# A change to a kernel

A Trainium2 kernel in raw Bass for eight cores. Each change is traced through the code before it is run; then its result is given, and at the end why.

## The inputs

From the reference program:

~~~python
kernel_name = 'mk_seq_postln_d1_jaxref_1024_9d717e'
def setup_inputs(seed: int = 0):
    np.random.seed(seed)
    _w = jnp.asarray
    def _L0_attn_setup():
        import jax, jax.numpy as jnp
        import numpy as np
        import math
        NUM_RFS = 1024
        DIM = 1024
        OUT_DIM = 1024
        B, S = (4, 2048)
        def _rfs(xw, ab, AB, gs):
            dot_products = jnp.einsum('...d,rd->...r', xw, ab[:, None] * gs)
            correction = (0.5 * jnp.sum(xw * xw, axis=-1))[..., None] * (ab * ab)
            return 1.0 / math.sqrt(NUM_RFS) * AB * jnp.exp(dot_products - correction)
        key = jax.random.key(seed)
        k1, k2, k3, k4 = jax.random.split(key, 4)
        x = jax.random.normal(k1, (B, S, DIM), dtype=jnp.float32) * 0.03
        input_weights = jax.random.normal(k2, (OUT_DIM, DIM), dtype=jnp.float32) * 0.03
        xis = jax.random.uniform(k3, (NUM_RFS,), dtype=jnp.float32) * 0.5
        proj_matrix = jax.random.normal(k4, (NUM_RFS, DIM), dtype=jnp.float32)
        return {'x': x, 'input_weights': input_weights, 'xis': xis, 'proj_matrix': proj_matrix}
    _L0_attn_in = _L0_attn_setup()
    def _L0_ffn_setup():
        import jax, jax.numpy as jnp
        import numpy as np
        DIM = 1024
        HIDDEN = 3072
        SCALE = 1.0 / 127.0
        def _dequant(w_int, dtype):
            return w_int.astype(dtype) * jnp.asarray(SCALE, dtype)
        key = jax.random.key(seed)
        k_x, k_g, k_u, k_d = jax.random.split(key, 4)
        x = jax.random.normal(k_x, (4, 2048, DIM), dtype=jnp.float32)
        w_gate = jax.random.randint(k_g, (HIDDEN, DIM), -127, 128, dtype=jnp.int32)
        w_up = jax.random.randint(k_u, (HIDDEN, DIM), -127, 128, dtype=jnp.int32)
        w_down = jax.random.randint(k_d, (DIM, HIDDEN), -127, 128, dtype=jnp.int32)
        return {'x': x, 'w_gate': w_gate, 'w_up': w_up, 'w_down': w_down}
    _L0_ffn_in = _L0_ffn_setup()
    _d = {
        "L0_attn_x": _L0_attn_in["x"],
        "L0_attn_input_weights": _L0_attn_in["input_weights"],
        "L0_attn_xis": _L0_attn_in["xis"],
        "L0_attn_proj_matrix": _L0_attn_in["proj_matrix"],
        "L0_ffn_w_gate": _L0_ffn_in["w_gate"],
        "L0_ffn_w_up": _L0_ffn_in["w_up"],
        "L0_ffn_w_down": _L0_ffn_in["w_down"],
    }
    _x0 = _d["L0_attn_x"]
    _d["L0_attn_x"] = jax.random.normal(jax.random.fold_in(jax.random.key(seed), 1), (2, 8192, 1024), dtype=_x0.dtype)
    del _x0
    return _d
~~~

## The kernel

This version passes the check below. Lines that stand in the diff are not repeated here, as marked.

~~~python
import math
import numpy as np
import ml_dtypes
import concourse.bass as bass
import concourse.mybir as mybir
from concourse.bass_utils import run_bass_kernel_spmd
F32 = mybir.dt.float32
BF16 = mybir.dt.bfloat16
I8 = mybir.dt.int8
AF = mybir.ActivationFunctionType
OP = mybir.AluOpType
NCORES = 8
D = 1024
H = 3072
T = 2048
TILE = 512
NT = T // TILE
NM = T // 128
DK = D // 128
RC = D // 128
HC = H // 128
HP = HC // 2
LN32 = math.log(32.0)
KB = 1024
SLOT = 7 * 1024
A_BLOCK = {1: 4, 2: 5, 3: 0, 4: 1, 5: 6, 6: 3, 7: 2}
B_BLOCK = {1: 4, 2: 0, 3: 2, 4: 3, 5: 1, 6: 6, 7: 5}
SBUF0 = 16512
ENGINES = ("sync", "gpsimd", "vector", "scalar", "tensor")
class Prog:
    def __init__(self, nc):
        self.nc = nc
        self.q = {e: [] for e in ENGINES}
        self.sem = {}
        self.count = {}
        self.waited = {}
    def counter(self, name):
        if name not in self.sem:
            self.sem[name] = self.nc.alloc_semaphore(name)
            self.count[name] = 0
        return self.sem[name]
    def wait(self, eng, *tokens):
        for tok in tokens:
            if tok is None:
                continue
            name, val = tok
            if self.waited.get((eng, name), 0) >= val:
                continue
            self.waited[eng, name] = val
            self.q[eng].append(lambda e, h=self.sem[name], v=val: e.wait_ge(h, v))
    def run(self, eng, fn, *tokens):
        self.wait(eng, *tokens)
        self.q[eng].append(fn)
    def mark(self, eng, fn, *tokens, by=1, name=None):
        self.wait(eng, *tokens)
        name = name or "s_" + eng
        h = self.counter(name)
        self.count[name] += by
        self.q[eng].append(lambda e: fn(e).then_inc(h, by))
        return name, self.count[name]
    def dma(self, eng, name, dst, src, *tokens):
        return self.mark(eng, lambda e: e.dma_start(dst, src), *tokens, by=16, name=name)
def build_nc():
    nc = bass.Bass("TRN2", target_bir_lowering=False)
    xfm_h = nc.dram_tensor("xfm", [128, NT * 4096], F32, kind="ExternalInput")
    xtok_h = nc.dram_tensor("xtok", [T, D], F32, kind="ExternalInput")
    projT_h = nc.dram_tensor("projT", [128, 8192], F32, kind="ExternalInput")
    iwT_h = nc.dram_tensor("iwT", [128, 8192], F32, kind="ExternalInput")
    wgu_h = nc.dram_tensor("wgu", [128, HC * 2048], I8, kind="ExternalInput")
    wd_h = nc.dram_tensor("wd", [128, HC * 1024], I8, kind="ExternalInput")
    t_hbm = nc.dram_tensor("t_hbm", [128, 7, 6144], BF16, kind="Internal")
    x1_hbm = nc.dram_tensor("x1_hbm", [T, D], BF16, kind="Internal")
    xisc_h = nc.dram_tensor("xisc", [128, DK], F32, kind="ExternalInput")
    out_h = nc.dram_tensor("out", [T, D], F32, kind="ExternalOutput")
    p = Prog(nc)
    def at(name, kb, cols, dt):
# ... lines 77 to 83 stand in the diff
    lnst2 = at("lnst2", 1.375, 8 * 16, F32)
    proj = at("proj", 2, 8192, BF16)
    iw = at("iw", 18, 8192, BF16)
    xf = at("xf", 34, NT * 4096, BF16)
# ... lines 88 to 101 stand in the diff
    hact = at("hact", 58, HC * 2048, BF16)
# ... lines 103 to 108 stand in the diff
    xres = at("xres", 190, 8 * 1024, BF16)
    junk2 = at("junk2", 206, 512, BF16)
    P = nc.alloc_psum_tensor("P", [128, 8 * 512], F32)
    def bank(b, n=1):
        return P[:, b * 512:(b + n) * 512]
# ... lines 114 to 120 stand in the diff
    ld_x, ld_pj, ld_iw = {}, {}, {}
    def load_x(t, k):
        o = t * 4096 + k * 1024
        ld_x[t, k] = load(f"ld_x{t}{k}", xf[:, o:o + 1024], xfm_h[:, o:o + 1024])
    def load_pj(g, k):
        o = g * 4096 + k * 1024
        ld_pj[g, k] = load(f"ld_pj{g}{k}", proj[:, o:o + 1024], projT_h[:, o:o + 1024])
    for k in range(4):
        load_x(0, k)
        load_pj(0, k)
    t_ident = p.mark("gpsimd", lambda e: e.affine_select(
        ident[:, :], identsrc[:, :], [[-1, 128]], OP.is_equal, 0.0, base=0, channel_multiplier=1), t_src)
    for k in range(4):
# ... lines 134 to 171 stand in the diff
        s = n % 2
        ld_ring[n] = load(f"ld_ring{s}", ring[:, s * SLOT:s * SLOT + 4096],
                          wgu_h[:, ORDER[n] * 4096:(ORDER[n] + 1) * 4096], *tokens)
    def ring_sums(n, w):
        w_sum[n, w] = sums(lambda i: slot_block(n % 2, i, w * 512, w * 512 + 512), (ld_ring[n],), ["gpsimd"] * 5)
    ld_xt = {}
# ... lines 178 to 235 stand in the diff
    t_exp = {}
    def evict_exp(ps, sb, t_s, rc, width, out, t_mm):
        s = arg_n[0] % 2
        arg_n[0] += 1
        a = arg[:, s * 1024:s * 1024 + width]
        t_arg = p.mark("vector", lambda e: e.scalar_tensor_tensor(
            a, sb, xisc[:, rc:rc + 1], ps, OP.mult, OP.add), t_mm, t_s, t_xis, arg_used.get(s))
        t_out = p.mark("scalar", lambda e: e.activation(
            out, a, AF.Exp, bias=biasx[:, rc:rc + 1], scale=xisc[:, rc:rc + 1]), t_arg, t_bias)
        arg_used[s] = t_out
        return t_arg, t_out
    def feat_mm(rc, dk, t, b, g):
        lhsT = proj[:, g * 4096 + dk * 512 + (rc % 4) * 128:g * 4096 + dk * 512 + (rc % 4) * 128 + 128]
        rhs = xf[:, t * 4096 + dk * 512:t * 4096 + (dk + 1) * 512]
        fn = lambda e: e.matmul(bank(b), lhsT, rhs, start=(dk == 0), stop=(dk == DK - 1))
        w = (ld_x[t, dk // 2], ld_pj[g, dk // 2], freed[b] if dk == 0 else None)
        if dk == DK - 1:
            return p.mark("tensor", fn, *w)
        p.run("tensor", fn, *w)
        return None
    def feat_unit(t, g, mid=None):
        b0 = 4 * (unit[0] % 2)
        unit[0] += 1
        toks = {}
        for dk in range(DK):
            if dk == 6 and mid is not None:
                mid((b0 + 7) % 8)
            for j in range(4):
                toks[j] = feat_mm(4 * g + j, dk, t, b0 + j, g)
        return b0, toks
    def feat_evict(t, g, b0, toks):
        for j in range(4):
            rc = 4 * g + j
            o = (t % 2) * 512
            freed[b0 + j], t_exp[t, rc] = evict_exp(
                bank(b0 + j), sbc[:, o:o + 512], s_ready[t], rc, 512,
                fe[:, t * 4096 + rc * 512:t * 4096 + (rc + 1) * 512], toks[j])
            sbc_used[t] = freed[b0 + j]
    t_wexp = {}
    def w_mm(rc, dk, oh, b):
        lhsT = proj[:, (rc // 4) * 4096 + dk * 512 + (rc % 4) * 128:(rc // 4) * 4096 + dk * 512 + (rc % 4) * 128 + 128]
        rhs = iw[:, dk * 1024 + oh * 512:dk * 1024 + (oh + 1) * 512]
        fn = lambda e: e.matmul(bank(b), lhsT, rhs, start=(dk == 0), stop=(dk == DK - 1))
        w = (ld_iw[dk // 2], freed[b] if dk == 0 else None)
        if dk == DK - 1:
            return p.mark("tensor", fn, *w)
        p.run("tensor", fn, *w)
        return None
    def w_unit(n, mid=None):
        b0 = 4 * (unit[0] % 2)
        unit[0] += 1
        toks = {}
        for dk in range(DK):
            for j in range(2):
                for oh in range(2):
                    toks[j] = w_mm(2 * n + j, dk, oh, b0 + 2 * j + oh)
        if mid is not None:
            mid((b0 + 4) % 8 + 2)
        return b0, toks
    sw_ready = [None]
    def w_evict(n, b0, toks):
        for j in range(2):
            rc = 2 * n + j
# ... lines 299 to 342 stand in the diff
    feat_evict(3, 1, *u)
    t_mm1 = ("s_tensor", p.count["s_tensor"])
    ln_done = {}
    def ln_stats(n, z, t_z):
        c = 8 * (n % 8)
        col = lambda j: lnst[:, c + j:c + j + 1]
        t_m = p.mark("vector", lambda e: e.tensor_scalar_mul(col(1), col(0), -1.0 / D), t_z)
        t_m2 = p.mark("vector", lambda e: e.scalar_tensor_tensor(
            col(2), col(1), -1.0, col(1), OP.mult, OP.mult), t_m)
        t_v = p.mark("vector", lambda e: e.tensor_scalar_add(col(3), col(2), 1e-5), t_m2)
        t_s = p.mark("scalar", lambda e: e.activation(junk[:, :], z, AF.Square, accum_out=col(4)), t_z)
        t_l = p.mark("scalar", lambda e: e.activation(
            col(5), col(4), AF.Ln, bias=col(3), scale=1.0 / D), t_v, t_s)
        t_r = p.mark("scalar", lambda e: e.activation(col(6), col(5), AF.Exp, scale=-0.5), t_l)
        return col(1), col(6), t_r
    def attn_mm(i, oh, rc, b):
        t, m = divmod(i, 4)
        lhsT = fe[:, t * 4096 + rc * 512 + m * 128:t * 4096 + rc * 512 + (m + 1) * 128]
        rhs = wt[:, rc * 1024 + oh * 512:rc * 1024 + (oh + 1) * 512]
        fn = lambda e: e.matmul(bank(b), lhsT, rhs, start=(rc == 0), stop=(rc == RC - 1))
        w = (t_exp[t, rc], t_wexp[rc], freed[b] if rc == 0 else None)
        if rc == RC - 1 and oh == 1:
            return p.mark("tensor", fn, *w)
# ... lines 366 to 373 stand in the diff
        s = i % 3
        z = z1[:, s * 1024:(s + 1) * 1024]
        xt = xtok[:, (i % 4) * 1024:(i % 4 + 1) * 1024]
        c = 8 * (i % 8)
        t_z = p.mark("vector", lambda e: e.scalar_tensor_tensor(
            z, bank(b0, 2), 1.0, xt, OP.mult, OP.add, accum_out=lnst[:, c:c + 1]),
            tok, ld_xt[i], ln1.get(i - 3))
        freed[b0] = freed[b0 + 1] = t_z
        z1_read[i] = t_z
# ... lines 383 to 388 stand in the diff
        st_x1[i] = p.dma("sync", f"st_x1{i % 4}", x1_hbm[i * 128:(i + 1) * 128, :], x1k[:, o:o + 1024], ln1[i])
    t_x1t, turned, st_x1 = {}, {}, {}
    def turn(i, b):
        t, m = divmod(i, 4)
        pt = bank(b).bitcast(BF16)
        for dk in range(DK):
            fn = lambda e, dk=dk: e.transpose(
                pt[:, dk * 128:(dk + 1) * 128], x1k[:, (i % 4) * 1024 + dk * 128:(i % 4) * 1024 + (dk + 1) * 128], ident[:, :])
            if dk == DK - 1:
                tok = p.mark("tensor", fn)
            else:
                p.run("tensor", fn, ln1[i], t_ident, freed[b] if dk == 0 else None)
        turned[i] = tok
        dst = x1t[:, t * 4096:(t + 1) * 4096].rearrange("p (dk n) -> p dk n", dk=DK)[:, :, m * 128:(m + 1) * 128]
        src = pt.rearrange("p (dk n) -> p dk n", dk=DK)
        t_x1t[i] = freed[b] = p.mark("scalar", lambda e: e.activation(dst, src, AF.Copy), tok, t_mm1)
    x_op = {}
    def x_block(pr, i):
        if i < 4:
            row, col = ((0, 0), (1, 1), (0, 1), (1, 0))[i]
            o = (2 * pr + col) * 4096 + row * 2048
# ... lines 410 to 426 stand in the diff
    def hslot(s, half, tile):
        o = s * 4096 + half * 2048 + tile * 512
        return hact[:, o:o + 512]
    def product(k, n, pr, w, b, start, stop, *tokens):
        i, j = A_BLOCK[k], B_BLOCK[k]
        for dk in range(4):
            lhsT = slot_block(n % 2, i, w * 512 + dk * 128, w * 512 + (dk + 1) * 128)
            rhs = x_block(pr, j)[:, dk * 512:(dk + 1) * 512]
            fn = lambda e, dk=dk, lhsT=lhsT, rhs=rhs: e.matmul(
                bank(b), lhsT, rhs, start=(start and dk == 0), stop=(stop and dk == 3),
                skip_group_check=not start)
            if dk == 3:
                return p.mark("tensor", fn)
            p.run("tensor", fn, *w_sum[n, w][i], *x_op[pr][j], *tokens)
    def gate_up(u, n, pr, w):
        s = ORDER[n]
        bB, bC, bA, bZ = range(4 * w, 4 * w + 4)
        sc = 1.0 if w == 0 else 1.0 / 16129.0
        par = w * 2 + u % 2
        eb = ebuf[:, par * 512:(par + 1) * 512]
        wb = wbuf[:, par * 512:(par + 1) * 512]
        t4 = product(4, n, pr, w, bB, True, True, freed[bB])
        c4 = p.mark("scalar", lambda e: e.activation(eb, bank(bB), AF.Copy, scale=sc), t4, eb_free.get(par))
        t5 = product(5, n, pr, w, bC, True, True, freed[bC])
        e1 = p.mark("vector", lambda e: e.scalar_tensor_tensor(eb, bank(bC), -sc, eb, OP.mult, OP.add), t5, c4)
        t1 = product(1, n, pr, w, bA, True, True, freed[bA])
        e2 = p.mark("vector", lambda e: e.scalar_tensor_tensor(eb, bank(bA), sc, eb, OP.mult, OP.add), t1, e1)
        t6 = product(6, n, pr, w, bZ, True, True, freed[bZ])
        w1 = p.mark("vector", lambda e: e.scalar_tensor_tensor(
            wb, bank(bZ), sc, eb, OP.mult, OP.add), t6, e2, wb_free.get(par))
        freed[bZ] = w1
        t2 = product(2, n, pr, w, bB, False, True, c4)
        t3 = product(3, n, pr, w, bC, False, True, e1)
        t7 = product(7, n, pr, w, bA, True, True, e2)
        unit_pe[u] = t7
        h = {(i, j): hslot(s, i, 2 * pr + j) for i in range(2) for j in range(2)}
        late = (ln1[NM - 1],) + (tuple(st_x1[i] for i in range(NM - 4, NM)) + (turned[NM - 1],) if s == 0 else ())
        if w == 0:
            def silu(i, j, src, *tokens):
                return p.mark("scalar", lambda e: e.activation(h[i, j], src, AF.Silu, scale=1.0 / 127.0), *tokens)
            g21 = silu(1, 0, bank(bB), t2, *late)
            w2 = p.mark("vector", lambda e: e.scalar_tensor_tensor(wb, bank(bC), sc, wb, OP.mult, OP.add), t3, w1)
            g12 = silu(0, 1, bank(bC), t3, w2)
            w3 = p.mark("vector", lambda e: e.scalar_tensor_tensor(
                wb, bank(bB), -sc, wb, OP.mult, OP.add), t2, g21, w2)
            e3 = p.mark("vector", lambda e: e.scalar_tensor_tensor(eb, bank(bA), sc, eb, OP.mult, OP.add), t7, w1)
            wb_free[par] = silu(1, 1, wb, w3)
            eb_free[par] = silu(0, 0, eb, e3)
            freed[bB], freed[bC], freed[bA] = w3, g12, e3
            t_h[u] = eb_free[par]
            return
        sg = t_h[u]
        def mult(i, j, b, *tokens):
            return p.mark("vector", lambda e: e.scalar_tensor_tensor(
                h[i, j], bank(b), sc, h[i, j], OP.mult, OP.mult), sg, *tokens)
        h21 = mult(1, 0, bB, t2)
        w2 = p.mark("vector", lambda e: e.scalar_tensor_tensor(wb, bank(bC), sc, wb, OP.mult, OP.add), t3, w1)
        w3 = p.mark("vector", lambda e: e.scalar_tensor_tensor(wb, bank(bB), -sc, wb, OP.mult, OP.add), t2, w2)
        h12 = mult(0, 1, bC, t3)
        e3 = p.mark("vector", lambda e: e.scalar_tensor_tensor(eb, bank(bA), sc, eb, OP.mult, OP.add), t7, w1)
        wb_free[par] = p.mark("gpsimd", lambda e: e.tensor_tensor(h[1, 1], wb, h[1, 1], OP.mult), w3, sg)
        eb_free[par] = p.mark("gpsimd", lambda e: e.tensor_tensor(h[0, 0], eb, h[0, 0], OP.mult), e3, sg)
        freed[bB], freed[bC], freed[bA] = w3, h12, e3
        t_h[u] = (e3, eb_free[par])
    units = [(0, 0), (1, 0), (0, 1), (1, 1)] + [(n, pr) for n in range(2, HP) for pr in range(2)]
    for u, (n, pr) in enumerate(units):
# ... lines 493 to 506 stand in the diff
    def load_t(i):
# ... lines 508 to 515 stand in the diff
        o = ((1 - row) * 4096 if row else 0) + m * 1024
        o = row * 4096 + m * 1024
# ... lines 518 to 524 stand in the diff
        load_xr(0, 1, m)
    load_t(0)
    load_t(1)
    for m in range(4):
        load_xr(0, 0, m)
    load_t(2)
    s_op = {}
    s_used = {}
    def h_block(pr, i):
        row, col = ((0, 0), (1, 1), (0, 1), (1, 0))[i]
        return hact[:, :].rearrange("p (s h t n) -> p s h t n", s=HP, h=2, t=4)[:, :, col, 2 * pr + row, :]
    def s_sum(pr, o):
        i, j, op = {6: (0, 2, OP.add), 4: (0, 1, OP.add), 5: (3, 1, OP.add),
                    3: (3, 0, OP.subtract), 2: (2, 1, OP.subtract)}[o]
        if o < 4:
            dst = h_block(pr, o)
            behind = s_op[pr, {3: 5, 2: 6}[o]]
        else:
            b = o % 2 if o != 4 else 1
            b = {6: 0, 4: 1, 5: 0}[o]
            dst = sbuf[b][:, :].rearrange("p (s n) -> p s n", s=HP)
            behind = s_used.get(b) or unit_pe[last]
        a, c = h_block(pr, i), h_block(pr, j)
        s_op[pr, o] = p.mark("vector", lambda e: e.tensor_tensor(dst, a, c, op), behind, *h_done[pr])
    h_done = {0: t_h[last - 1], 1: t_h[last]}
    def s_view(pr, o):
        if o < 4:
            return h_block(pr, o)
        return sbuf[{6: 0, 4: 1, 5: 0}[o]][:, :].rearrange("p (s n) -> p s n", s=HP)
    def zq(row, col, m):
        o = m * 2048 + row * 1024 + col * 512
        return zd[:, o:o + 512]
    st_out = {}
    part = {}
    def lcol(row, m, j):
        c = 16 * (4 * row + m) + j
        return lnst2[:, c:c + 1]
    junk_used = [None]
    def square_half(row, col, m, tok):
        junk_used[0] = p.mark("scalar", lambda e: e.activation(
            junk2[:, :], zq(row, col, m), AF.Square, accum_out=lcol(row, m, 2 + col)), tok, junk_used[0])
        return junk_used[0]
    def norm_out(pr, row, m, t_a, t_early, early, late):
        col = lambda j: lcol(row, m, j)
        t_e = p.mark("vector", lambda e: e.tensor_scalar(
            col(4), col(2 + early), 1.0 / D, 1e-5, OP.mult, OP.add), t_early)
        t_q = square_half(row, late, m, t_a)
        t_m = p.mark("vector", lambda e: e.tensor_scalar(col(5), col(0), col(1), 1.0 / D, OP.add, OP.mult), t_a)
        t_n = p.mark("vector", lambda e: e.tensor_scalar(col(6), col(0), col(1), -1.0 / D, OP.add, OP.mult), t_a)
        t_v = p.mark("vector", lambda e: e.scalar_tensor_tensor(
            col(7), col(6), col(5), col(4), OP.mult, OP.add), t_n, t_e)
        t_l = p.mark("scalar", lambda e: e.activation(
            col(8), col(2 + late), AF.Ln, bias=col(7), scale=1.0 / D), t_v, t_q)
        t_r = p.mark("scalar", lambda e: e.activation(col(9), col(8), AF.Exp, scale=-0.5), t_l)
        z = zd[:, m * 2048 + row * 1024:m * 2048 + (row + 1) * 1024]
        t_o = p.mark("vector", lambda e: e.tensor_scalar(z, z, col(6), col(9), OP.add, OP.mult), t_r)
        i = 8 * pr + 4 * row + m
        st_out[pr, row, m] = p.dma("sync", f"st{row}{m}", out_h[i * 128:(i + 1) * 128, :], z, t_o)
    def add(out, b, sc, other, acc, *tokens):
        if acc is None:
            return p.mark("vector", lambda e: e.scalar_tensor_tensor(
                out, bank(b), sc, other, OP.mult, OP.add), *tokens)
        return p.mark("vector", lambda e: e.scalar_tensor_tensor(
            out, bank(b), sc, other, OP.mult, OP.add, accum_out=acc), *tokens)
    def pool(out, a, c, op, *tokens):
        return p.mark("gpsimd", lambda e: e.tensor_tensor(out, a, c, op), *tokens)
    zt = {}
    def down_evict(pr, k, m, b, tok):
        z11, z12, z21, z22 = zq(0, 0, m), zq(0, 1, m), zq(1, 0, m), zq(1, 1, m)
        x0, x1 = xr(0, m), xr(1, m)
        if k == 4:
            zt[m] = {21: add(z21, b, 1.0, x1[:, 0:512], None, tok, ld_xr[pr, 1, m], st_out.get((pr - 1, 1, m)))}
            freed[b] = zt[m][21]
            return
        q = zt[m]
        if k == 5:
            q[12] = add(z12, b, 1.0, x0[:, 512:1024], None, tok, ld_xr[pr, 0, m], st_out.get((pr - 1, 0, m)))
            q[11] = add(z11, b, -1.0, z21, None, q[21])
            freed[b] = q[11]
        elif k == 1:
            q[11] = freed[b] = add(z11, b, 1.0, z11, None, tok, q[11])
        elif k == 3:
            q[12] = freed[b] = add(z12, b, 1.0, z12, lcol(0, m, 1), tok, q[12])
            q["q12"] = square_half(0, 1, m, q[12])
            q[22] = pool(z22, z11, z12, OP.add, q[11], q[12])
            t = pool(z11, z11, x0[:, 0:512], OP.add, q[22])
            q[11] = pool(z11, z11, x1[:, 0:512], OP.subtract, t)
            t = pool(z22, z22, x0[:, 512:1024], OP.subtract, q[22])
            q[22] = xr_done[pr, m] = pool(z22, z22, x1[:, 512:1024], OP.add, t)
        elif k == 7:
            q[11] = freed[b] = add(z11, b, 1.0, z11, lcol(0, m, 0), tok, q[11])
            norm_out(pr, 0, m, q[11], q["q12"], 1, 0)
        elif k == 2:
            q[21] = freed[b] = add(z21, b, 1.0, z21, lcol(1, m, 0), tok, q[21])
            q["q21"] = square_half(1, 0, m, q[21])
            q[22] = pool(z22, z22, z21, OP.subtract, q[22], q[21])
        else:
            q[22] = freed[b] = add(z22, b, 1.0, z22, lcol(1, m, 1), tok, q[22])
            norm_out(pr, 1, m, q[22], q["q21"], 0, 1)
    def down(i):
        pr, k = i // 7, SEQ[i % 7]
        o = A_BLOCK[k]
        ready = s_op[pr, o] if o > 1 else None
        view = s_view(pr, o)
        t_b = tbuf[i % 3]
        for m in range(4):
            b = (4 * i + m) % 8
            for s in range(HP):
                lhsT = view[:, s, m * 128:(m + 1) * 128]
                rhs = t_b[:, s * 512:(s + 1) * 512]
                fn = lambda e, lhsT=lhsT, rhs=rhs, s=s, b=b: e.matmul(
                    bank(b), lhsT, rhs, start=(s == 0), stop=(s == HP - 1))
                if s == HP - 1:
                    tok = p.mark("tensor", fn)
                elif s == 0:
                    p.run("tensor", fn, ld_t[i], ready, *h_done[pr], freed[b])
                else:
                    p.run("tensor", fn)
            down_evict(pr, k, m, b, tok)
        t_pe[i] = tok
        if o in (6, 4, 5):
            s_used[{6: 0, 4: 1, 5: 0}[o]] = tok
        if i + 3 < 14:
            load_t(i + 3)
    s_sum(0, 6)
    for i in range(14):
        pr, k = i // 7, SEQ[i % 7]
        down(i)
        if k == 4:
            s_sum(pr, 4)
        elif k == 5:
            s_sum(pr, 2)
        elif k == 1:
            s_sum(pr, 5)
        elif k == 3:
            s_sum(pr, 3)
        elif k == 2 and pr == 0:
            s_sum(1, 6)
            for m in range(4):
                load_xr(1, 1, m)
                load_xr(1, 0, m)
    p.wait("sync", *st_out.values())
    with nc.Block() as block:
        @block.sync
        def _(e):
            for f in p.q["sync"]:
                f(e)
        @block.gpsimd
        def _(e):
            for f in p.q["gpsimd"]:
                f(e)
        @block.vector
        def _(e):
            for f in p.q["vector"]:
                f(e)
        @block.scalar
        def _(e):
            for f in p.q["scalar"]:
                f(e)
        @block.tensor
        def _(e):
            for f in p.q["tensor"]:
                f(e)
    return nc
_NC_CACHE = None
def _get_nc():
    global _NC_CACHE
    if _NC_CACHE is None:
        _NC_CACHE = build_nc()
    return _NC_CACHE
def kernel(L0_attn_x, L0_attn_input_weights, L0_attn_xis, L0_attn_proj_matrix,
           L0_ffn_w_gate, L0_ffn_w_up, L0_ffn_w_down):
    x = np.asarray(L0_attn_x, dtype=np.float32)
    iw = np.asarray(L0_attn_input_weights, dtype=np.float32)
    xis = np.asarray(L0_attn_xis, dtype=np.float32)
    proj = np.asarray(L0_attn_proj_matrix, dtype=np.float32)
    wg = np.asarray(L0_ffn_w_gate, dtype=np.int32)
    wu = np.asarray(L0_ffn_w_up, dtype=np.int32)
    wd = np.asarray(L0_ffn_w_down, dtype=np.int32)
    def pack(mT, nchunk):
        f = mT.shape[1]
        return np.ascontiguousarray(
            mT.reshape(nchunk, 128, f).transpose(1, 0, 2).reshape(128, nchunk * f))
    xr = x.reshape(16384, D)
    xfmT = xr.T
    projT = np.ascontiguousarray(
        proj.T.reshape(DK, 128, 2, 512).transpose(1, 2, 0, 3).reshape(128, 8192))
    iwT = pack(np.ascontiguousarray(iw.T), DK)
    quads = ((0, 0), (1, 1), (0, 1), (1, 0))
# ... lines 714 to 722 stand in the diff
        xfc = xfmT[:, c * T:(c + 1) * T].reshape(DK, 128, NT, TILE)
        xfc = np.ascontiguousarray(
            xfc.transpose(1, 2, 0, 3).reshape(128, NT * 4096))
        in_maps.append(dict(
            xfm=xfc, xtok=np.ascontiguousarray(xr[c * T:(c + 1) * T]),
            projT=projT, iwT=iwT, wgu=wgu, wd=wdT, xisc=xisc))
    nc = _get_nc()
    res = run_bass_kernel_spmd(nc, in_maps, core_ids=list(range(NCORES)))
    out = np.concatenate([res.results[c]["out"] for c in range(NCORES)], axis=0)
    return out.reshape(2, 8192, D)
~~~

## The check

Each version is built for the chip and then run in the instruction-level simulator with its race detector on. The run must end, and the outputs must be finite and agree with the reference within bounds. A version can fail by a data race, a semaphore race, a deadlock, NaN or inf, wrong values, a read of memory that it has not written, or a refusal by the build. The simulator fills memory that was never written with NaN and refuses most reads of bytes that still belong to an earlier tile.

## Change 1, to the kernel above

~~~diff
--- before.py
+++ after.py
@@ -77,7 +77,7 @@
         return nc.alloc_sbuf_tensor_at(name, [128, cols], dt, offset=SBUF0 + int(kb * KB))
     ident = at("ident", 0, 128, BF16)
     identsrc = at("identsrc", 0.25, 128, BF16)
-    ones32 = at("ones32", 0.5, 128, F32)
+    mhalf = at("mhalf", 0.5, 128, BF16)
     xisc = at("xisc_sb", 1, DK, F32)
     biasx = at("biasx", 1.0625, DK, F32)
     lnst = at("lnst", 1.125, 8 * 8, F32)
@@ -88,14 +88,13 @@
     wt = at("wt", 66, 8192, BF16)
     fe = at("fe", 82, NT * 4096, BF16)
     xtok = at("xtok_sb", 114, 4 * 1024, F32)
-    sqw = at("sqw", 114, 7 * 1024, F32)
+    sqw = at("sqw", 114, 8192, BF16)
     z1 = at("z1", 130, 3 * 1024, F32)
-    sbc = at("sbc", 142, 2 * 512, F32)
+    sqx = at("sqx", 130, 2 * 4096, BF16)
     swbc = at("swbc", 146, 1024, F32)
-    sq = at("sq", 182, 2 * 1024, F32)
-    acc = at("acc", 190, 1024, F32)
-    arg = at("arg", 194, 2 * 1024, F32)
-    junk = at("junk", 202, 1024, BF16)
+    sbc = at("sbc", 150, 2 * 512, F32)
+    arg = at("arg", 182, 2 * 1024, F32)
+    junk = at("junk", 196, 1024, BF16)
     x1k = at("x1k", 58, 4 * 1024, BF16)
     x1t = at("x1t", 2, NT * 4096, BF16)
     xsum = at("xsum", 34, 2 * 3 * 2048, BF16)
@@ -103,6 +102,7 @@
     ring = at("ring", 154, 2 * SLOT, BF16)
     ebuf = at("ebuf", 182, 4 * 512, F32)
     wbuf = at("wbuf", 190, 4 * 512, F32)
+    stage5 = at("stage5", 198, 7 * 512, BF16)
     zd = at("zd", 2, 8 * 1024, F32)
     tbuf = [at(f"tbuf{i}", kb, 6144, BF16) for i, kb in enumerate((154, 34, 178))]
     sbuf = [at(f"sbuf{i}", kb, 6144, BF16) for i, kb in enumerate((46, 166))]
@@ -114,7 +114,7 @@
     freed = {b: None for b in range(8)}
     t_xis = p.dma("sync", "ld_xis", xisc[:, :], xisc_h[:, :])
     t_src = p.mark("vector", lambda e: e.memset(identsrc[:, :], 1.0))
-    t_ones = p.mark("vector", lambda e: e.memset(ones32[:, :], 1.0))
+    t_half = p.mark("vector", lambda e: e.memset(mhalf[:, :], -0.5))
     t_bias = p.mark("vector", lambda e: e.tensor_scalar_add(biasx[:, :], xisc[:, :], -LN32), t_xis)
     def load(name, dst, src, *tokens):
         return p.dma("gpsimd", name, dst, src, *tokens)
@@ -134,38 +134,41 @@
         load_pj(1, k)
     def sums(view, toks, plan):
         out = {0: toks, 1: toks}
-        todo = ((6, 0, 2, OP.add), (4, 0, 1, OP.add), (3, 3, 0, OP.subtract), (5, 3, 1, OP.add), (2, 2, 1, OP.subtract))
-        todo = [todo[i] for i in (0, 1, 3, 2, 4)]
-        for (o, i, j, op), eng in zip(todo, plan):
-            behind = {3: out.get(5), 2: out.get(6)}.get(o, ())
-            out[o] = (p.mark(eng, lambda e, o=o, i=i, j=j, op=op: e.tensor_tensor(
-                view(o), view(i), view(j), op), *toks, *behind),)
+        for o, eng in zip((6, 4, 5, 3, 2), plan):
+            one_sum(out, o, view, toks, eng)
         return out
+    def one_sum(out, o, view, toks, eng):
+        i, j, op = {6: (0, 2, OP.add), 4: (0, 1, OP.add), 5: (3, 1, OP.add),
+                    3: (3, 0, OP.subtract), 2: (2, 1, OP.subtract)}[o]
+        behind = {3: out.get(5), 2: out.get(6)}.get(o, ())
+        out[o] = (p.mark(eng, lambda e: e.tensor_tensor(view(o), view(i), view(j), op), *toks, *behind),)
     def slot_block(s, i, lo=0, hi=1024):
         return ring[:, s * SLOT + i * 1024 + lo:s * SLOT + i * 1024 + hi]
-    ld_stage, st_stage = {}, {}
-    def stage_load(c):
-        s = c % 2
-        ld_stage[c] = load(f"ld_stage{s}", ring[:, s * SLOT:s * SLOT + 4096],
-                           wd_h[:, c * 4096:(c + 1) * 4096], st_stage.get(c - 2))
-    def stage_sums(c):
-        s = c % 2
-        done = sums(lambda i: slot_block(s, i), (ld_stage[c],), ["gpsimd"] * 5)
-        st_stage[c] = p.dma(
-            "gpsimd", f"st_stage{s}", t_hbm[:, :, c * 1024:(c + 1) * 1024],
-            ring[:, s * SLOT:(s + 1) * SLOT].rearrange("p (k n) -> p k n", k=7), *[done[o][0] for o in (6, 4, 5, 3, 2)])
+    ld_stage, st_stage, stage_done = {}, {}, {}
+    stage_buf = {}
+    def stage_block(s, i, n=1):
+        if s < 6:
+            o = (s % 4) * 3584 + i * 512
+            return ring[:, o:o + n * 512]
+        return stage5[:, i * 512:(i + n) * 512]
+    def stage_load(s):
+        b = s % 4 if s < 6 else 4
+        free = st_stage.get(s - 4 if s < 6 else s - 1 if s > 6 else None)
+        ld_stage[s] = load(f"ld_stage{b}", stage_block(s, 0, 4), wd_h[:, s * 2048:(s + 1) * 2048], free)
+    def stage_sums(s):
+        done = sums(lambda i: stage_block(s, i), (ld_stage[s],), ["gpsimd"] * 5)
+        stage_done[s] = [done[o][0] for o in (6, 4, 5, 3, 2)]
+    def stage_store(s):
+        b = s % 4 if s < 6 else 4
+        st_stage[s] = p.dma("sync", f"st_stage{b}", t_hbm[:, :, s * 512:(s + 1) * 512],
+                            stage_block(s, 0, 7).rearrange("p (k n) -> p k n", k=7), *stage_done[s])
     for t in (1, 2, 3):
         for k in range(4):
             load_x(t, k)
-        if t < 3:
-            stage_load(t - 1)
     for k in range(4):
         ld_iw[k] = load(f"ld_iw{k}", iw[:, k * 2048:(k + 1) * 2048], iwT_h[:, k * 2048:(k + 1) * 2048])
-    stage_sums(0)
-    stage_sums(1)
-    for c in (2, 3):
-        stage_load(c)
-        stage_sums(c)
+    for s in range(4):
+        stage_load(s)
     ORDER = list(range(1, HP)) + [0]
     ld_ring, w_sum = {}, {}
     def load_ring(n, *tokens):
@@ -178,58 +181,36 @@
     z1_read = {}
     def load_xt(i):
         s = i % 4
-        first = (ld_iw[3], t_accw) if i < 4 else ()
+        first = (ld_iw[3], sw_mm[0]) if i < 4 else ()
         ld_xt[i] = p.dma("sync", f"ld_xt{s}", xtok[:, s * 1024:(s + 1) * 1024],
                          xtok_h[i * 128:(i + 1) * 128, :], *first, z1_read.get(i - 4))
-    sq_used = {}
-    sq_n = [0]
-    acc_done = [None]
-    def square_sum(t):
-        last = None
-        for k in range(4):
-            n = sq_n[0]
-            sq_n[0] += 1
-            s = n % 2
-            if k == 0:
-                buf = acc[:, :]
-                busy = acc_done[0]
+    s_ready, sbc_used = {}, {}
+    sq_read = {}
+    t_sq = {}
+    def norm_x(t):
+        o = (t % 2) * 4096
+        for k in range(2):
+            a, b = k * 2048, (k + 1) * 2048
+            t_sq[t, k] = p.mark("vector", lambda e, a=a, b=b: e.tensor_tensor(
+                sqx[:, o + a:o + b], xf[:, t * 4096 + a:t * 4096 + b], xf[:, t * 4096 + a:t * 4096 + b], OP.mult),
+                ld_x[t, 2 * k], ld_x[t, 2 * k + 1], sq_read.get(t - 2))
+    def norm_x_mm(t, b):
+        o = (t % 2) * 4096
+        for dk in range(DK):
+            fn = lambda e, dk=dk: e.matmul(
+                bank(b), mhalf[:, :], sqx[:, o + dk * 512:o + (dk + 1) * 512], start=(dk == 0), stop=(dk == DK - 1))
+            if dk < DK - 1:
+                p.run("tensor", fn, t_sq[t, dk // 4], t_half, freed[b])
             else:
-                buf = sq[:, s * 1024:(s + 1) * 1024]
-                busy = sq_used.get(s)
-            o = t * 4096 + k * 1024
-            t_sq = p.mark("scalar", lambda e, buf=buf, o=o: e.activation(
-                buf, xf[:, o:o + 1024], AF.Square), ld_x[t, k], busy)
-            if k == 0:
-                last = t_sq
-            else:
-                last = p.mark("vector", lambda e, buf=buf: e.tensor_tensor(
-                    acc[:, :], acc[:, :], buf, OP.add), t_sq, last)
-                sq_used[s] = last
-        return last
-    def square_sum_w():
-        buf = lambda k: swbc[:, :] if k == 0 else sqw[:, (k - 1) * 1024:k * 1024]
-        t_sq = [p.mark("scalar", lambda e, k=k: e.activation(
-            buf(k), iw[:, k * 1024:(k + 1) * 1024], AF.Square), ld_iw[k // 2]) for k in range(8)]
-        lo, hi = t_sq[0], t_sq[4]
-        for k in range(1, 4):
-            lo = p.mark("gpsimd", lambda e, k=k: e.tensor_tensor(buf(0), buf(0), buf(k), OP.add), t_sq[k], lo)
-        for k in range(5, 8):
-            hi = p.mark("vector", lambda e, k=k: e.tensor_tensor(buf(4), buf(4), buf(k), OP.add), t_sq[k], hi)
-        return p.mark("vector", lambda e: e.tensor_tensor(buf(0), buf(0), buf(4), OP.add), lo, hi)
-    s_ready = {}
-    def norm_x(t):
-        t_acc = square_sum(t)
-        return p.mark("vector", lambda e: e.tensor_tensor(
-            acc[:, 0:512], acc[:, 0:512], acc[:, 512:1024], OP.add), t_acc)
-    sbc_used = {}
-    def norm_x_mm(t, t_acc, b):
-        t_mm = p.mark("tensor", lambda e: e.matmul(
-            bank(b), ones32[:, :], acc[:, 0:512], start=True, stop=True), t_acc, t_ones, freed[b])
-        acc_done[0] = t_mm
+                sq_read[t] = p.mark("tensor", fn)
         o = (t % 2) * 512
         s_ready[t] = p.mark("scalar", lambda e: e.activation(
-            sbc[:, o:o + 512], bank(b), AF.Copy, scale=-0.5), t_mm, sbc_used.get(t - 2))
+            sbc[:, o:o + 512], bank(b), AF.Copy), sq_read[t], sbc_used.get(t - 2))
         freed[b] = s_ready[t]
+    def norm_w(k):
+        a, b = k * 2048, (k + 1) * 2048
+        t_sq["w", k] = p.mark("vector", lambda e: e.tensor_tensor(
+            sqw[:, a:b], iw[:, a:b], iw[:, a:b], OP.mult), ld_iw[k])
     unit = [0]
     arg_used = {}
     arg_n = [0]
@@ -299,44 +280,55 @@
             t_arg, t_wexp[rc] = evict_exp(bank(b0 + 2 * j, 2), swbc[:, :], sw_ready[0], rc, 1024,
                                           wt[:, rc * 1024:(rc + 1) * 1024], toks[j])
             freed[b0 + 2 * j] = freed[b0 + 2 * j + 1] = t_arg
-    def norm_w_mm(t_acc):
-        def mid(b):
+    sw_mm = [None]
+    def norm_w_mm(b):
+        for dk in range(DK):
             for h in range(2):
-                t_mm = p.mark("tensor", lambda e, h=h: e.matmul(
-                    bank(b + h), ones32[:, :], swbc[:, h * 512:(h + 1) * 512], start=True, stop=True),
-                    t_acc, freed[b + h])
-            sw_ready[0] = p.mark("scalar", lambda e: e.activation(
-                swbc[:, :], bank(b, 2), AF.Copy, scale=-0.5), t_mm)
-            freed[b] = freed[b + 1] = sw_ready[0]
-        return mid
-    t_acc = norm_x(0)
+                fn = lambda e, dk=dk, h=h: e.matmul(
+                    bank(b + h), mhalf[:, :], sqw[:, dk * 1024 + h * 512:dk * 1024 + (h + 1) * 512],
+                    start=(dk == 0), stop=(dk == DK - 1))
+                if dk < DK - 1 or h == 0:
+                    p.run("tensor", fn, t_sq["w", dk // 2], freed[b + h])
+                else:
+                    sw_mm[0] = p.mark("tensor", fn)
+        sw_ready[0] = p.mark("scalar", lambda e: e.activation(swbc[:, :], bank(b, 2), AF.Copy), sw_mm[0])
+        freed[b] = freed[b + 1] = sw_ready[0]
+    norm_x(0)
     u = feat_unit(0, 0)
-    norm_x_mm(0, t_acc, 7)
+    norm_x_mm(0, 7)
     feat_evict(0, 0, *u)
+    norm_x(1)
     u = feat_unit(0, 1)
     feat_evict(0, 1, *u)
-    t_acc = norm_x(1)
-    u = feat_unit(1, 0, mid=lambda b: norm_x_mm(1, t_acc, b))
+    u = feat_unit(1, 0, mid=lambda b: norm_x_mm(1, b))
+    norm_x(2)
     feat_evict(1, 0, *u)
-    t_acc2 = norm_x(2)
     u = feat_unit(1, 1)
+    norm_x(3)
     feat_evict(1, 1, *u)
-    u = feat_unit(2, 0, mid=lambda b: norm_x_mm(2, t_acc2, b))
+    u = feat_unit(2, 0, mid=lambda b: norm_x_mm(2, b))
     feat_evict(2, 0, *u)
-    t_acc3 = norm_x(3)
+    norm_w(0)
+    norm_w(1)
     u = feat_unit(2, 1)
     feat_evict(2, 1, *u)
-    u = feat_unit(3, 0, mid=lambda b: norm_x_mm(3, t_acc3, b))
-    t_accw = square_sum_w()
+    norm_w(2)
+    norm_w(3)
+    u = feat_unit(3, 0, mid=lambda b: norm_x_mm(3, b))
     feat_evict(3, 0, *u)
     for n in range(4):
-        u = w_unit(n, mid=norm_w_mm(t_accw) if n == 0 else None)
+        u = w_unit(n, mid=norm_w_mm if n == 0 else None)
+        if n == 0:
+            for i in range(4):
+                load_xt(i)
         w_evict(n, *u)
-    for c in (4, 5):
-        stage_load(c)
-        stage_sums(c)
-    for n in range(2):
-        load_ring(n, st_stage[4 + n])
+    for s in range(6):
+        stage_sums(s)
+        stage_store(s)
+        if s < 2:
+            stage_load(s + 4)
+    for n in (1, 0):
+        load_ring(n, *[st_stage[s] for s in ((2, 3) if n == 1 else (4, 5))])
         for w in range(2):
             ring_sums(n, w)
     u = feat_unit(3, 1)
@@ -366,8 +358,8 @@
         p.run("tensor", fn, *w)
         return None
     ln1 = {}
-    def attn(i):
-        b0 = 2 * (i % 3)
+    def attn(i, between=None):
+        b0 = 2 * ((i + 2) % 3)
         for rc in range(RC):
             for oh in range(2):
                 tok = attn_mm(i, oh, rc, b0 + oh)
@@ -383,6 +375,8 @@
         if i + 4 < NM:
             load_xt(i + 4)
         negm, rstd, t_r = ln_stats(i, z, t_z)
+        if between is not None:
+            between()
         o = (i % 4) * 1024
         ln1[i] = p.mark("vector", lambda e: e.tensor_scalar(
             x1k[:, o:o + 1024], z, negm, rstd, OP.add, OP.mult), t_r, t_mm1, turned.get(i - 4), st_x1.get(i - 4))
@@ -410,17 +404,17 @@
             return x1t[:, o:o + 2048]
         o = (pr * 3 + i - 4) * 2048
         return xsum[:, o:o + 2048]
-    def x_sums(pr, plan):
-        toks = tuple(t_x1t[i] for i in range(8 * pr, 8 * pr + 8))
-        x_op[pr] = sums(lambda i: x_block(pr, i), toks + (t_mm1,), plan)
-    for i in range(4):
-        load_xt(i)
+    def x_sum(pr, o):
+        toks = tuple(t_x1t[i] for i in range(8 * pr, 8 * pr + 8)) + (t_mm1,)
+        out = x_op.setdefault(pr, {0: toks, 1: toks})
+        one_sum(out, o, lambda i: x_block(pr, i), toks, "vector")
+    x_todo = [5, 3, 4, 6, 2]
+    def x_sum_next():
+        x_sum(0, x_todo.pop(0))
     for i in range(NM):
-        attn(i)
+        attn(i, x_sum_next if 10 <= i < 15 else None)
         if i >= 2:
             turn(i - 2, 6 + i % 2)
-        if i == 11:
-            x_sums(0, ["gpsimd", "gpsimd", "vector", "vector", "gpsimd"])
     t_h = {}
     eb_free, wb_free = {}, {}
     unit_pe = {}
@@ -493,14 +487,28 @@
         gate_up(u, n, pr, 0)
         if u == 0:
             turn(NM - 2, 6)
+        if u == 1:
+            x_sum(1, 3)
+            x_sum(1, 4)
         gate_up(u, n, pr, 1)
         if u == 0:
             turn(NM - 1, 3)
-            x_sums(1, ["gpsimd", "vector", "vector", "vector", "gpsimd"])
-        if pr == 1 and n + 2 < HP:
-            load_ring(n + 2, unit_pe[u])
-            for w in range(2):
-                ring_sums(n + 2, w)
+            x_sum(1, 5)
+        if u == 1:
+            x_sum(1, 6)
+            x_sum(1, 2)
+        if pr == 1:
+            s = {0: 6, 1: 7, 3: 8, 5: 9, 7: 10, 9: 11}.get(n)
+            if n + 2 < HP:
+                load_ring(n + 2, unit_pe[u])
+            if s is not None:
+                stage_load(s)
+            if n + 2 < HP:
+                for w in range(2):
+                    ring_sums(n + 2, w)
+            if s is not None:
+                stage_sums(s)
+                stage_store(s)
     SEQ = (4, 5, 1, 3, 7, 2, 6)
     last = len(units) - 1
     ld_t, t_pe = {}, {}
@@ -508,8 +516,8 @@
         b = i % 3
         first = {0: (unit_pe[last - 2],), 1: (unit_pe[last - 1],),
                  2: (unit_pe[last], *t_h[last])}.get(i, ())
-        ld_t[i] = p.dma("sync", f"ld_t{b}", tbuf[b][:, :], t_hbm[:, B_BLOCK[SEQ[i % 7]], :],
-                        *first, t_pe.get(i - 3), *[st_stage[c] for c in range(6)])
+        ld_t[i] = p.dma("sync" if i < 3 else "scalar", f"ld_t{b}", tbuf[b][:, :], t_hbm[:, B_BLOCK[SEQ[i % 7]], :],
+                        *first, t_pe.get(i - 3), *st_stage.values())
     ld_xr = {}
     xr_done = {}
     def xr(row, m):
@@ -518,7 +526,7 @@
         return xres[:, o:o + 1024]
     def load_xr(pr, row, m):
         i = 8 * pr + 4 * row + m
-        behind = (ln1[NM - 1],) if row else (unit_pe[last], *t_h[last])
+        behind = (st_stage[11],) if row else (unit_pe[last], *t_h[last])
         ld_xr[pr, row, m] = p.dma("sync", f"ld_xr{row}{m}", xr(row, m), x1_hbm[i * 128:(i + 1) * 128, :],
                                   st_x1[i], *(behind if pr == 0 else (xr_done[0, m],)))
     for m in range(4):
@@ -714,9 +722,9 @@
     gu = np.stack([wg.astype(np.int8), wu.astype(np.int8)]).reshape(2, 2, HP, 128, 2, 4, 128)
     gu = np.stack([gu[:, i, :, :, j] for i, j in quads])
     wgu = np.ascontiguousarray(gu.transpose(5, 2, 0, 1, 4, 3).reshape(128, HC * 2048))
-    wdq = wd.T.astype(np.int8).reshape(2, 6, 2, 128, 2, 512)
-    wdq = np.stack([wdq[i, :, :, :, j] for i, j in quads])
-    wdT = np.ascontiguousarray(wdq.transpose(3, 1, 0, 2, 4).reshape(128, HC * 1024))
+    wdq = wd.T.astype(np.int8).reshape(2, HP, 128, 2, 512)
+    wdq = np.stack([wdq[i, :, :, j] for i, j in quads])
+    wdT = np.ascontiguousarray(wdq.transpose(2, 1, 0, 3).reshape(128, HC * 1024))
     xisc = np.ascontiguousarray(xis.reshape(DK, 128).T)
     in_maps = []
     for c in range(NCORES):
~~~

### Trace

1. Hunks in order.
 - `ones32` becomes `mhalf` (bf16, 0.5–0.75 KB).
 - `sqw` becomes bf16 at 114–130, new `sqx` 130–146, `swbc` 146–150, `sbc` 150–154, `arg` 182–190, `junk` 196–198. `sq` and `acc` go.
 - `stage5` is added at 198–205.
 - `sums` is split into `one_sum`.
 - Staging uses 512-column chunks, 12 of them, four buffers in `ring` plus `stage5`; stores move to sync; semaphores become `ld_stage0..4` and `st_stage0..4`.
 - `load_xt` waits on `sw_mm[0]`. Norms become vector squares plus eight matmuls per bank.
 - The prologue is reordered, and ring loads run n=1 then n=0.
 - `attn` banks rotate and gain `between`. `x_sum` is spread over attn 10–14 and units 0–1.
 - Stages 6–11 run inside the gate/up loop. `load_t` for i≥3 moves to scalar. `load_xr` row 1 waits on `st_stage[11]`. The host layout of wd changes.

2. Layout. `sqx` is 2·4096·2 = 16384 bytes, ending at 146 where `swbc` starts. `sbc` ends at 154 where `ring` starts. `ring` is 28 KB, ending at 182 where `arg` starts. `junk` ends at 198 where `stage5` starts, and `stage5` (7168 bytes) ends at 205, below `junk2` at 206. Overlaps remaining in time include `sqw`/`xtok`, `sqx`/`z1`, `arg`/`ebuf`, `junk`/`wbuf`, `stage5`/`xres`.

3. x norms. `norm_x(0)` writes slot 0 after `ld_x[0,0..3]`. `norm_x_mm` at dk 0–3 waits for `t_sq[t,0]` (columns 0–2047) and at dk 4–6 for `t_sq[t,1]`; dk 7 follows on the same queue. Is slot reuse guarded? `norm_x(2)` is recorded after `norm_x_mm(0,7)`, so `sq_read.get(0)` exists. `norm_x(3)` is recorded after the mid call in `feat_unit(1,0)`, so `sq_read[1]` exists. Slot 0 of `sbc` for t=2 waits for `sbc_used[0]`. Closed.

4. Banks of those sums. Units 0, 2, 4 and 6 are feature units with b0=0, so `(b0+7)%8` is 7. Its last user, the unit on banks 4–7, was already evicted in program order, and the first matmul waits for `freed[7]`. The next unit on 4–7 waits for `freed[7] = s_ready[t]`. The eight matmuls in bank 7 are one group, start at dk 0. `w_unit(0)` is unit 7 with b0=4, so its mid gets bank 2 and uses 2 and 3; `feat_evict(3,0)` freed them, and `w_unit(1)` waits for `freed[2]` and `freed[3]`. No clash.

5. w norms. `norm_w(k)` squares 2048 columns after `ld_iw[k]`; the matmul reads dk·1024 and waits for `t_sq["w", dk//2]`, the matching chunk. dk 7 with h=0 has waits, and h=1 follows in order. `t_half` is not named there, but the tensor queue waited for it in `norm_x_mm(0)`. Values: -0.5 is exact in bf16, products accumulate in fp32 PSUM, and the Copy drops the old `scale=-0.5`, so the sign is kept once. Rounding each square in bf16 moves half the sum for x by about 0.03 out of about 512; times xis² ≤ 0.25 that is below 1% of a feature, and the features with large xis are vanishingly small. The residual dominates the layer norm. Operands are legal: bf16 both sides, K=M=128, N=512.

6. `xtok` over `sqw`: the first four `load_xt` calls come after `w_unit(0)` and its mid, so `sw_mm[0]` is a real token, the last matmul reading `sqw`. `z1` over `sqx`: the vector write waits for an attention matmul marked after every `sq_read`; the Trainium skill's TensorE page says matmuls complete in program order. Closed.

7. Staging chunks 0–5. Buffer b = s%4 starts at b·3584, and 4·3584 = 14336 fills `ring`. Loads 0–3 need no wait on fresh memory. Load 4 waits for `st_stage[0]`, load 5 for `st_stage[1]`. Ring n=1 covers columns 7168–14335, buffers 2 and 3, and waits for stores 2 and 3. Ring n=0 covers buffers 0 and 1, whose last users are chunks 4 and 5, and waits for both. Does the reversed order leave one out? No: each half names its own last users.

8. Staging 6–11. `stage_load(6)` evaluates `st_stage.get(None)`, which is None, on memory nobody used. Load 7 waits for `st_stage[6]`, and so on to 11 at n=9. The store reads all seven blocks after five sum tokens; blocks 0 and 1 are covered, since the sums waited for the load. Each name has one DMA in flight: store s+4 is issued after sums that follow a load that waited for store s. `ld_stage4` and `st_stage4` chain the same way. The wait for value 16 on a name that later reaches 96 is met by the first store alone, as every later store was gated on its predecessor.

9. Host layout: `reshape(2, HP, 128, 2, 512)`, stacked to [4, 12, 128, 512], transposed to [128, 12, 4, 512], gives 24576 columns. Chunk s loads s·2048, the four blocks of hidden chunk s, and lands at t_hbm columns s·512. `down` reads `t_b[:, s*512:...]`. The indices agree.

10. `one_sum` closures: i, j, op, o and view are locals of each call and are not assigned again after the lambda, so late binding does no harm. For x, the order 5,3,4,6,2 puts in-place 3 behind 5 and in-place 2 behind 6; 4 reads 0 and 1, 6 reads 0 and 2. At attn(10), `turn(7)` has been recorded, so `t_x1t[0..7]` exist. Five calls at i=10..14 finish `x_op[0]`. For pair 1, `x_sum(1,5)` follows `turn(15)`, then 3, 4, 6, 2 in unit 1, before unit 2, the first with pr=1. Writes into xsum wait for `t_mm1`.

11. `attn` banks are 4,5 / 0,1 / 2,3 for i = 0, 1, 2, and i=15 ends on 4,5. Turns use 6 and 7. Unit 0 with w=0 waits for `freed[0..3]`. `turn(15,3)` waits for `freed[3] = w1`, and its copy becomes the next owner token. Closed.

12. `ebuf` over `arg`: the scalar write `c4` waits for a product that waited for `t_x1t`, later scalar marks than the last read of `arg`. `junk` over `wbuf` slot 3: the vector first writes it in unit 1, and `ln1[15]` on that queue waited for `t_r`, after the last Square. `xres` row 1 is 198–206, over `stage5`; waiting for `st_stage[11]` covers the last chunk, and `junk` is no longer there. Row 0 (190–198) keeps `unit_pe[last], *t_h[last]`.

13. `load_t` on scalar: i=3 waits for `t_pe[0]`, which follows `ld_t[0]`, so `ld_t0` is not shared in flight across the two queues. ACT-issued DMA is HWDGE and needs no cast here. `st_stage.values()` is read after all 12 exist. Can the new scalar waits lock? Every token names an instruction recorded earlier, and all queues follow recording order, so no cycle can form.

14. Weighing. No fault was found. The riskiest new access is `stage5` reused by six chunks and then overwritten by `load_xr` row 1; `behind = (st_stage[11],) if row` closes it. Next is `load_ring` over the staging quarters, closed by the stores named per half. The bf16 squares carry a small numerical risk. The forecast is a pass.

Verdict before the run: it passes the check (chance of passing: 88 in 100).

### Result

The version failed with a data race.

~~~text
RaceCondition: Single-core race (core 0)
READ(sqx_58) without proper synchronization with prior op WRITE(sqx_58) which is DVE instruction #16, but this READ is only synchronized with DVE instructions through #15.
Prior Instruction I-880 : DVE TensorTensor out=[dt.bfloat16@sqx_58_set:[[8192, 128], [1, 2048]]] in=[dt.bfloat16@xf_52_set+8192:[[16384, 128], [1, 2048]], dt.bfloat16@xf_52_set+8192:[[16384, 128], [1, 2048]]] op=AluOpType.mult  update:S[s_vector]++1
Current Instruction I-3311 :  PE Matmult out=[dt.float32@P_set+3584:[[4096, 128], [1, 512]]] in=[dt.bfloat16@sqx_58_set+512:[[8192, 128], [1, 512]], dt.bfloat16@mhalf_45_set:[[128, 128], [1, 128]]] start_tensor_calc=True stop_tensor_calc=False tile_size=(128, 128) tile_position=(0, 0) 
~~~

## Trying a fix

The write is DVE mark 16: three setup marks, squares 4–5, evictions 6–9, squares 10–11, evictions 12–15, then `norm_x(2)`. Its `xf` offset 8192 confirms t=2. The read goes to bank 7 (`P` offset 3584) with start True, so it is dk 0, yet its `sqx` offset is 512; slot 1 should give 4096. It belongs to `norm_x_mm(1, b)`, which waits through 15 by `freed[7]`. The matmul lambdas bind `dk` but read `o` when replayed, after `o = (t % 2) * 512` has rebound it. For t=1 and 3 they therefore read slot 0 at a wrong offset; for even t both values are 0. The change set this off by putting `sqx[:, o + dk * 512:...]` in front of that assignment. The two offsets need separate names. Renaming the `sbc` one leaves the squares and waits intact. The other printed new closures do not rebind their captured offsets.

~~~diff
--- before.py
+++ after.py
@@ -204,7 +204,7 @@
             else:
                 sq_read[t] = p.mark("tensor", fn)
-        o = (t % 2) * 512
+        so = (t % 2) * 512
         s_ready[t] = p.mark("scalar", lambda e: e.activation(
-            sbc[:, o:o + 512], bank(b), AF.Copy), sq_read[t], sbc_used.get(t - 2))
+            sbc[:, so:so + 512], bank(b), AF.Copy), sq_read[t], sbc_used.get(t - 2))
         freed[b] = s_ready[t]
     def norm_w(k):
~~~

With `so` for `sbc`, `o` stays 0 or 4096 for the matmuls, so t=1 and t=3 read the slot their `t_sq` tokens cover, and `sq_read` guards its reuse. No wait, count or space changes. The run stopped at an early read, so a later fault in staging, the reused `stage5` or the moved loads could still show, and bf16 squares carry a small numerical risk. Those orders recount as closed, which favours a pass. Chance of passing: 86 in 100.

The patched version passed the check.

The pass confirms the rename, though the patched version was not run on a chip. It cures the fault, adds no wait and gives up nothing of the change; the printed code shows no second place to mend. The cause says t=1 and 3 "read slot 0 at a wrong offset": that holds for dk 0 to 6, but dk 7 reads columns 4096–4607, the start of slot 1.

## Why change 1 failed

The rule is Python scoping, seen in the code: a queued lambda reads an enclosing local when it is called, inside `nc.Block()`. Before the change the matmul lambda read `acc[:, 0:512]` and captured no offset. A chip would be harmed too: t=1 and t=3 sum mostly another tile's squares, and t=1 also races with the overwrite by `norm_x(2)`. The t=3 reads wait for `t_sq[3, 0]` and do not race.

The trace in hindsight. Step 3 went wrong. It followed `sq_read` and the dk chunks as if `o` kept the value `(t % 2) * 4096` until the queued lambda runs, and it closed slot reuse on recording order. The second assignment to `o` stands a few lines below in the same function, and `fn = lambda e, dk=dk:` does not bind `o`. Evaluating the index at t=1 with the last value shows the slip; t=0 hides it.

Step 10 raised late binding, but only for `one_sum`, whose locals are never rebound. Step 5 judged the numerics of the norm on the assumption that the right squares are summed, which is false for t=1 and t=3. Step 13 shows that no cycle forms, and does not bear on this race. Step 14's "No fault was found" and its list of risky accesses inherit the error of step 3, and `sqx` is not in that list.

To carry over. Where a change queues lambdas for later execution, list every free variable of each one and look for any assignment to it that runs after the lambda is queued and before it is called: further down the same function, on a later trip of a loop, or in an enclosing function. Evaluate the index with the last value on a trip where that value differs from the one meant, here an odd `t`, as well as on trip 0.
